# A change to a kernel

A Trainium2 kernel in raw Bass. Each change is traced through the code before it is run; then its result is given, and at the end why.

## The inputs

From the reference program:

~~~python
kernel_name = 'mk_flamingo_gated_d4_seqx_r8_4c2d30'
~~~

The reference program's inputs, by name, type and shape:

~~~text
x: float32 [16, 56, 256]
ctx_512: float32 [16, 1500, 64]
g_xattn: float32 [4]
g_ffn: float32 [4]
L0_xattn_Wq: float32 [256, 256]
L0_xattn_Wkv_expand: float32 [512, 64]
L0_xattn_Wout: float32 [256, 256]
L0_ffn_router_weight: float32 [64, 256]
L0_ffn_router_bias: float32 [64]
L0_ffn_expert_bias: float32 [64, 256]
L1_xattn_Wq: float32 [2048, 256]
L1_xattn_w_kc_q: float32 [16, 128, 192]
L1_xattn_w_kc_kv: float32 [16, 128, 64]
L1_xattn_W_qr: float32 [16, 192, 64]
L1_xattn_W_kr: float32 [16, 64, 64]
L1_xattn_Wo: float32 [256, 2048]
L1_ffn_w_gate: float32 [1024, 256]
L1_ffn_w_up: float32 [1024, 256]
L1_ffn_w_down: float32 [256, 1024]
L2_xattn_Wq: float32 [2048, 256]
L2_xattn_w_kc_q: float32 [16, 128, 192]
L2_xattn_w_kc_kv: float32 [16, 128, 64]
L2_xattn_W_qr: float32 [16, 192, 64]
L2_xattn_W_kr: float32 [16, 64, 64]
L2_xattn_Wo: float32 [256, 2048]
L2_ffn_SU_ug: float32 [256]
L2_ffn_SU_dp: float32 [1024]
L2_ffn_Wscale_ug: float32 [2048]
L2_ffn_Wscale_dp: float32 [256]
L2_ffn_W_up: float32 [1024, 256]
L2_ffn_W_gate: float32 [1024, 256]
L2_ffn_W_down: float32 [256, 1024]
L3_xattn_Wq: float32 [256, 256]
L3_xattn_Wkv_expand: float32 [512, 64]
L3_xattn_Wout: float32 [256, 256]
L3_ffn_router_w: float32 [8, 256]
L3_ffn_w_gate_up: float32 [8, 256, 1024]
L3_ffn_w_down: float32 [8, 512, 256]
L3_ffn_shared_gate_up: float32 [256, 1024]
L3_ffn_shared_down: float32 [512, 256]
~~~

## The kernel

This version passes the check below. Parts that the changes do not touch are left out, as marked.

~~~python
from contextlib import ExitStack
import numpy as np
import concourse.bass as bass
from concourse import mybir
F32 = mybir.dt.float32
F32R = mybir.dt.float32r
BF16 = mybir.dt.bfloat16
ACT = mybir.ActivationFunctionType
ALU = mybir.AluOpType
X = mybir.AxisListType.X
B, S, C = 16, 56, 256
T = B * S
# ... lines 13 to 16 left out
LK, DC = 1500, 64
NH = 16
HP = NH // 2
HD = C // NH
SK = 64
KT, KP = 12, 125
# ... lines 23 to 26 left out
SLOT_TILES = (T - NE) // 128 + NE
# ... lines 28 to 33 left out
def constants():
    def tables(length, dim):
# ... lines 36 to 60 left out
    c["later"] = np.tile(np.arange(8, dtype=np.float32), (128, 1))
# ... lines 62 to 64 left out
        self.eng, self.sem, self.n = eng, sem, 0
# ... lines 66 to 69 left out
class Arena:
    def __init__(self, nc, name, words):
        self.ctx, self.words = ExitStack(), words
        self.mem = self.ctx.enter_context(nc.sbuf_tensor(name, [128, words], F32))
        self.taken = []
    def place(self, shape, dt):
        elements = int(np.prod(shape[1:]))
        words = (elements * mybir.dt.size(dt) + 3) // 4
        at = 0
        for first, n in self.taken:
            if first - at >= words:
                break
            at = first + n
# ... lines 83 to 95 left out
        self.nc, self.ctx, self.stage, self.arena = nc, ctx, stage, arena
    def sb(self, name, shape, dt=F32):
        if self.arena is None:
            return self.ctx.enter_context(self.nc.sbuf_tensor(f"{self.stage}_{name}", shape, dt))
        view, where = self.arena.place(shape, dt)
        self.ctx.callback(self.arena.free, where)
        return view
    def ps(self, name, shape, dt=F32):
        return self.ctx.enter_context(self.nc.psum_tensor(f"{self.stage}_{name}", shape, dt))
    def sem(self, name):
        s = self.nc.alloc_semaphore(f"{self.stage}_{name}")
        USED.append(s)
        return s
class Weights:
    def __init__(self, nc, g, stage):
        self.ctx = ExitStack()
# ... lines 112 to 120 left out
        for part in self.zeros:
            pool.memset(part, 0.0).then_inc(self.cleared, 1)
    def load(self, sp):
        if self.zeros:
            sp.wait_ge(self.cleared, len(self.zeros))
        for dst, src in self.loads:
            sp.dma_start(dst, src).then_inc(self.came, 16)
# ... lines 128 to 136 left out
class Norm:
# ... lines 138 to 193 left out
    def vector_tile(self, dve, t):
        g, at = self.g, slice(t, t + 1)
# ... lines 196 to 208 left out
def begin(nc, g, d, ahead):
    with ExitStack() as ctx:
# ... lines 211 to 214 left out
        raw = a.sb("gates_raw", [128, 8])
# ... lines 216 to 242 left out
def causal_attention(nc, g, d, layer, weights, ahead, magnitudes=None, loads=None, loaded=True):
    gate = g.gates[0:TP, layer:layer + 1]
    NP = B // 2
    with ExitStack() as ctx:
# ... lines 247 to 257 left out
        mx = a.sb("mx", [128, 2, NH])
# ... lines 259 to 277 left out
        scores_done = a.sem("scores_done")
        shifted = a.sem("shifted")
        exp_done = a.sem("exp_done")
# ... lines 281 to 289 left out
        with nc.Block() as block:
# ... lines 291 to 318 left out
            def _(pe):
# ... lines 320 to 345 left out
                def scores(p):
                    pe.wait_ge(keys_ready, 4 * p + 4)
                    if p >= 2:
                        pe.wait_ge(shifted, p - 1)
                    for c in range(CC):
                        pe.matmul(ps_s[p % 2][:, c, :], identb[:, :], maskb[:, :, :], start=True, stop=False)
                    for e in range(2):
                        b = 2 * p + e
                        for c in range(CC):
                            last = pe.matmul(ps_s[p % 2][64 * e:64 * e + 64, c, :], qT[:, c, b * S:b * S + 64],
                                             keys[:, (4 * p + 2 * e + c) % 8, :, :], start=False, stop=True)
                    last.then_inc(scores_done, 1)
# ... lines 358 to 392 left out
            def _(act):
# ... lines 394 to 413 left out
                def exp(p):
                    act.wait_ge(shifted, p + 1)
                    act.activation(sc[:, p % 3, :, :], sc[:, p % 3, :, :], ACT.Exp).then_inc(exp_done, 1)
                def take(p):
# ... lines 418 to 424 left out
                    act.copy(oT[:, :, p * TP:(p + 1) * TP].rearrange("q c (e s) -> q c e s", e=2),
                             ps_o[:, 0:256].rearrange("q (c e s) -> q c e s", c=2, e=2)[:, :, :, 0:S]).then_inc(o_taken, 1)
# ... lines 427 to 432 left out
            def _(dve):
                norm.vector(dve)
                step = Chain(dve, chain)
                if magnitudes is not None:
                    dve.wait_ge(lanes_came, 16)
                    dve.tensor_reduce(magnitudes, lanes[:, :], X, ALU.add, apply_absolute_value=True).then_inc(lanes_summed, 1)
                def soft(p):
                    u = p % 2
                    dve.wait_ge(scores_done, p + 1)
# ... lines 442 to 445 left out
                    scores = ps_s[p % 2][:, :, :].rearrange("p c (h k) -> p (c h) k", k=SK)
                    step(dve.tensor_reduce(mx[:, u, :], scores, X, ALU.max))
                    dve.tensor_tensor(sc[:, p % 3, :, :], scores, mx[:, u, :].unsqueeze(2).to_broadcast([128, NH, SK]),
                                      ALU.subtract).then_inc(shifted, 1)
                def normalise(p):
                    u = p % 2
                    dve.wait_ge(exp_done, p + 1)
# ... lines 453 to 457 left out
                def add(p):
                    dve.wait_ge(y_done, p + 1)
                    dve.scalar_tensor_tensor(out=g.x[:, p, :], in0=ps_y[0:TP, 0:C], scalar=gate, in1=g.x[:, p, :],
                                             op0=ALU.mult, op1=ALU.add).then_inc(x_done, 1)
# ... lines 462 to 474 left out
def top8_ffn(nc, g, weights, ahead):
    E = 64
    gate = g.gates[0:TP, 4:5]
    with ExitStack() as ctx:
# ... lines 479 to 483 left out
        mx = a.sb("mx", [TP, NT])
# ... lines 485 to 494 left out
        exp_done = a.sem("exp_done")
# ... lines 496 to 502 left out
        with nc.Block() as block:
# ... lines 504 to 511 left out
            def _(pe):
# ... lines 513 to 520 left out
                for t in range(NT):
                    if t >= 2:
                        pe.wait_ge(wT_ready, t - 1)
                    pe.transpose(ps_t[0:E, t % 2, 0:TP], e[:, t, :], g.ident[0:TP, 0:TP]).then_inc(turned, 1)
# ... lines 525 to 529 left out
            def _(act):
                norm.scalar(act)
                act.wait_ge(shifted, 1)
                act.activation(e[:, :, :], e[:, :, :], ACT.Exp).then_inc(exp_done, 1)
                for t in range(NT):
                    act.wait_ge(turned, t + 1)
                    act.copy(wT[:, t, :], ps_t[0:E, t % 2, 0:TP]).then_inc(wT_ready, 1)
            @block.vector
            def _(dve):
# ... lines 539 to 545 left out
                dve.tensor_tensor(e[:, :, :], e[:, :, :], wide(mx[:, :]), ALU.subtract).then_inc(shifted, 1)
                dve.wait_ge(exp_done, 1)
# ... lines 548 to 553 left out
                dve.tensor_tensor(e[:, :, :], e[:, :, :], wide(mx[:, :]), ALU.mult).then_inc(w_ready, 1)
                step(dve.tensor_reduce(top[:, :], m8[:, :, :], X, ALU.add))
                step(dve.tensor_tensor(top[:, :], top[:, :], mx[:, :], ALU.mult))
                for t in range(NT):
# ... lines 558 to 562 left out
                    dve.scalar_tensor_tensor(out=g.x[:, t, :], in0=y[:, t, :], scalar=gate, in1=g.x[:, t, :],
                                             op0=ALU.mult, op1=ALU.add).then_inc(x_done, 1)
def wait_from(eng, sem, value):
    if not (isinstance(value, int) and value <= 0):
        eng.wait_ge(sem, value)
# ... lines 568 to 577 left out
def out_weights_scalar(act, f, fold):
    for j in range(HP):
        act.wait_ge(f["folded"], j + 1)
        act.copy(fold[:, j, :], f["ps"][:, j % 2, 0:C]).then_inc(f["taken"], 1)
def plain_weights(nc, g, d):
    w = Weights(nc, g, "q1_w")
    both = lambda name, n: [d[name].rearrange("r (j e i) -> r j e i", j=HP, e=2)[:, :, e, :] for e in range(2)]
# ... lines 585 to 592 left out
def queries_plain(nc, g, d, q, fold, w):
    IC = DQ // 2
    with ExitStack() as ctx:
# ... lines 596 to 607 left out
        with nc.Block() as block:
            @block.tensor
            def _(pe):
# ... lines 611 to 626 left out
                def fold_a(j):
# ... lines 628 to 630 left out
                    for c in range(CC):
                        for e in range(2):
                            at = (2 * c + e) * 128
# ... lines 634 to 658 left out
            def _(act):
                def take_z(j):
# ... lines 661 to 663 left out
                    act.copy(z[:, j % 2, :, :, :].rearrange("p u e n -> p (u e n)"), ps_z[0:IC, j % 2, 0:256]).then_inc(z_ready, 1)
                def take_y(j):
# ... lines 666 to 668 left out
                    act.copy(y[:, j % 2, :, :, :].rearrange("p u e n -> p (u e n)"), ps_y[:, j % 2, 0:256]).then_inc(y_ready, 1)
                def take_a(j):
                    act.wait_ge(a_done, j + 1)
                    src = ps_q[:, j % 2, :].rearrange("p (c e v n) -> p c e v n", c=CC, e=2, v=2)
                    for e in range(2):
                        last = act.copy(aw[:, j, :, e, :], src[:, :, e, e, :])
# ... lines 675 to 684 left out
                for n in range(2 * HP):
                    j, h = n // 2, n % 2
                    act.wait_ge(q_done, n + 1)
                    act.copy(q[:, j, h * HALF:(h + 1) * HALF], ps_q[:, n % 2, 0:HALF]).then_inc(q_taken, 1)
# ... lines 689 to 691 left out
def roped_weights(nc, g, d):
# ... lines 693 to 697 left out
    w.wkrT = w.put([128, HP, 2, DC], *((lambda b, e=e: b[64 * e:64 * e + 64, :, e, :], wkr[:, :, e, :]) for e in range(2)))
# ... lines 699 to 701 left out
    w.rope = w.put([128, 2, 3, S], (None, d["rope_q"]))
    return w
def queries_roped(nc, g, d, q, fold, w):
    with ExitStack() as ctx:
        a = Alloc(nc, ctx, "q2", g.arena)
        wqrT, wkrT, wcq, wq, rope = w.wqrT, w.wkrT, w.wcq, w.wq, w.rope
        wkv = a.sb("wkv", [128, NH, DC])
# ... lines 709 to 711 left out
        z = a.sb("z", [128, HP, 3, 2, 2, DC])
# ... lines 713 to 719 left out
        with nc.Block() as block:
# ... lines 721 to 725 left out
            def _(pe):
# ... lines 727 to 748 left out
                def wide(n):
# ... lines 750 to 752 left out
                    for c in range(CC):
                        at = (3 * j + t) * 128
                        last = pe.matmul(ps_g[:, n % 2, 0:HALF], G[:, c, at:at + 128], g.xnT[:, c, h * HALF:(h + 1) * HALF],
# ... lines 756 to 772 left out
            def _(act):
                for n in range(2 * HP):
                    act.wait_ge(z_done, n + 1)
                    act.copy(z[:, n // 2, :, n % 2, :, :].rearrange("p t e n -> p t (e n)"),
                             ps_q[:, n % 2, 0:3 * 128].rearrange("p (t n) -> p t n", t=3)).then_inc(z_ready, 1)
                for h in range(NH):
                    act.wait_ge(g_done, h + 1)
                    act.copy(G[:, :, h * DQ:(h + 1) * DQ], ps_g[:, h % 2, 0:CC * DQ].rearrange("p (c n) -> p c n", c=CC)).then_inc(g_ready, 1)
                norm.scalar(act)
                out_weights_scalar(act, f, fold)
                for n in range(2 * HP):
                    act.wait_ge(u_used, 3 * n + 3)
                    act.copy(q[:, n // 2, (n % 2) * HALF:(n % 2 + 1) * HALF], ps_q[:, n % 2, 0:HALF]).then_inc(q_taken, 1)
            @block.vector
            def _(dve):
                norm.vector(dve)
                for n in range(6 * HP):
                    dve.wait_ge(u_done, n + 1)
                    if n >= 2:
                        dve.wait_ge(u_used, n - 1)
                    for v in range(2):
                        dve.tensor_tensor(ur[:, n % 2, v, :].rearrange("p (b s) -> p b s", s=S),
                                          ps_g[:, n % 2, 0:HALF].rearrange("p (b s) -> p b s", s=S),
                                          rope[:, v, n % 3, :].unsqueeze(1).to_broadcast([128, B // 2, S]),
                                          ALU.mult).then_inc(u_ready, 1)
def latent_attention(nc, g, d, layer, q):
    G8 = NH * S
# ... lines 800 to 806 stand in the diff
        for r, n in ((0, 128),) if c != 3 else ((0, 64), (64, 64)):
            e = (c * 128 + r) // GH
            HALVES[e].append((c * 128 + r - e * GH, c, r, n))
    with ExitStack() as ctx:
        a = Alloc(nc, ctx, f"latent{layer}", None)
        rope = a.sb("rope", [KP, 2, KT, DC])
        raw = [a.sb(f"raw{u}", [KP, KT, DC]) for u in range(2)]
# ... lines 814 to 825 stand in the diff
        osb = a.sb("osb", [128, QTL, DC])
        psW = a.ps("psW", [128, 3, 512])
# ... lines 828 to 932 stand in the diff
                    if t == TURN_AT + 2:
                        wait_from(pe, out_taken, 2 * b)
                    to = psS[0:KP, (t if t <= TURN_AT else t + 1) % 2, :, :]
# ... lines 936 to 1048 stand in the diff
                    dve.wait_ge(rec_ready, b + 1)
                    wait_from(dve, out_turned, b)
# ... lines 1051 to 1095 stand in the diff
    gate = g.gates[0:TP, layer:layer + 1]
    with ExitStack() as ctx:
        a = Alloc(nc, ctx, f"out{layer}", g.arena)
        ps = a.ps("ps", [128, 2, 512])
        y_done, x_done, stats_done = a.sem("y_done"), a.sem("x_done"), a.sem("stats_done")
        norm = Norm(nc, a, g)
        with nc.Block() as block:
            @block.sync
            def _(sp):
                ahead.load(sp)
                ahead.wait(sp)
            @block.tensor
            def _(pe):
                for t in range(NT):
                    if t >= 2:
                        pe.wait_ge(x_done, t - 1)
                    for j in range(HP):
                        last = pe.matmul(ps[0:TP, t % 2, 0:C], q[:, j, t * TP:(t + 1) * TP], fold[:, j, :],
                                         start=(j == 0), stop=(j == HP - 1))
                    last.then_inc(y_done, 1)
                    if t >= 2:
                        norm.tensor_tile(pe, t - 2)
                norm.tensor_tile(pe, NT - 2)
# ... lines 1119 to 1128 left out
            def _(dve):
                for t in range(NT):
                    dve.wait_ge(y_done, t + 1)
                    dve.scalar_tensor_tensor(out=g.x[:, t, :], in0=ps[0:TP, t % 2, 0:C], scalar=gate, in1=g.x[:, t, :],
                                             op0=ALU.mult, op1=ALU.add).then_inc(x_done, 1)
# ... lines 1134 to 1143 left out
    ahead = following(nc, g, d)
    latent_output(nc, g, layer, g.q, g.fold, ahead)
    return ahead
def butterflies(eng, step, v, w, done, levels=(4, 2, 1)):
    src, dst = v, w
    for h in levels:
        pick = lambda t, k: t.rearrange("p (a u h) n -> p u a h n", u=2, h=h)[:, k, :, :, :]
        step(eng.tensor_tensor(pick(dst, 0), pick(src, 0), pick(src, 1), ALU.add))
        last = eng.tensor_tensor(pick(dst, 1), pick(src, 0), pick(src, 1), ALU.subtract)
# ... lines 1153 to 1156 left out
def ternary_weights(nc, g, d):
# ... lines 1158 to 1163 left out
    w.part = w.put([48, 3], (None, d["lanes"]))
    return w
def ternary_ffn(nc, g, w, ahead):
    gate = g.gates[0:TP, 5:6]
    NF = FF // 128
    with ExitStack() as ctx:
        a = Alloc(nc, ctx, "ffn1", g.arena)
        wf, had256, had128, part = w.wf, w.had256, w.had128, w.part
# ... lines 1172 to 1195 left out
        (ready, sums, w_ready, xh_done, xh_taken, xq_ready, xq_turned, xqT_ready, gu_done, silu_done, product_done, h_ready,
         h_turned, hT_ready, y_done, yq_ready, yq_turned, yqT_ready, o_done, x_done, pool_chain, chain) = (
            a.sem(n) for n in ("ready", "sums", "w_ready", "xh_done", "xh_taken", "xq_ready", "xq_turned", "xqT_ready",
                               "gu_done", "silu_done", "product_done", "h_ready", "h_turned", "hT_ready", "y_done", "yq_ready",
                               "yq_turned", "yqT_ready", "o_done", "x_done", "pool_chain", "dve_chain"))
        with nc.Block() as block:
            @block.sync
            def _(sp):
                ahead.load(sp)
                ahead.wait(sp)
            @block.gpsimd
            def _(pool):
                pool.memset(onesm[:, :], 1.0).then_inc(ready, 1)
                pool.tensor_copy(identb[:, :], g.ident[:, :]).then_inc(ready, 1)
                ahead.clear(pool)
                step = Chain(pool, pool_chain)
# ... lines 1212 to 1216 left out
            def _(pe):
                pe.wait_ge(ready, 3)
                pe.matmul(ps_gu[:, 0, 0:3], onesm[0:48, :], part[:, :], start=True, stop=True).then_inc(sums, 1)
# ... lines 1220 to 1246 left out
                def turn_h(t):
# ... lines 1248 to 1251 left out
                    for k in range(NF):
                        last = pe.transpose(ps_t[:, k // 4, (k % 4) * TP:(k % 4 + 1) * TP], h2[:, t % 2, k * 128:(k + 1) * 128],
                                            g.ident[0:TP, 0:TP])
# ... lines 1255 to 1291 left out
            def _(act):
                for t in range(NT):
                    act.wait_ge(xh_done, t + 1)
                    act.copy(xh[:, t, :], ps_y[0:TP, t % 2, 0:C]).then_inc(xh_taken, 1)
# ... lines 1296 to 1305 left out
                def take_h(t):
# ... lines 1307 to 1309 left out
                    act.copy(hT[:, :, :].rearrange("p (u k) n -> p u (k n)", u=2), ps_t[:, :, 0:4 * TP]).then_inc(hT_ready, 1)
                def take_quantised(t):
# ... lines 1312 to 1314 left out
                    act.copy(yqT[:, :, :].rearrange("p k n -> p (k n)"), ps_t[:, 0, :].bitcast(BF16)[:, 0:NF * TP]).then_inc(yqT_ready, 1)
# ... lines 1316 to 1325 left out
            def _(dve):
                step = Chain(dve, chain)
                dve.tensor_scalar(part[:, :], part[:, :], g.magnitudes[:, :], None, ALU.mult).then_inc(ready, 1)
                dve.wait_ge(sums, 1)
                step(dve.tensor_scalar(ws[:, :], ps_gu[:, 0, 0:3], 1.0 / (FF * C), 1e-5, ALU.mult, ALU.max))
                step(dve.reciprocal(rws[:, :], ws[:, :]))
                def quantise_weights(m):
                    step(dve.tensor_scalar(wf[:, m, :], wf[:, m, :], rws[:, m:m + 1], 1.0, ALU.mult, ALU.min))
                    step(dve.tensor_scalar(wf[:, m, :], wf[:, m, :], -1.0, ROUND, ALU.max, ALU.add))
                    dve.tensor_scalar(wb[:, m, :], wf[:, m, :], -ROUND, None, ALU.add).then_inc(w_ready, 1)
# ... lines 1336 to 1347 left out
                dve.tensor_scalar(xq[:, :, :], xh[:, :, :], ROUND, -ROUND, ALU.add, ALU.add).then_inc(xq_ready, 1)
# ... lines 1349 to 1353 left out
                def product(t):
# ... lines 1355 to 1364 left out
                def quantise(t, between):
                    at = slice(t, t + 1)
# ... lines 1367 to 1378 left out
                    dve.tensor_scalar(yq[:, :], wide, -ROUND, None, ALU.add).then_inc(yq_ready, 1)
                def add(t):
                    dve.wait_ge(o_done, t + 1)
                    dve.scalar_tensor_tensor(out=g.x[:, t, :], in0=ps_t[0:TP, 1, 0:C], scalar=s2[:, t:t + 1], in1=g.x[:, t, :],
                                             op0=ALU.mult, op1=ALU.add).then_inc(x_done, 1)
# ... lines 1384 to 1406 left out
def hadamard_ffn(nc, g, weights, ahead):
    gate = g.gates[0:TP, 6:7]
    NF = FF // 128
    with ExitStack() as ctx:
# ... lines 1411 to 1421 left out
        (had_ready, wd_ready, fold_done, fold_ready, xr_done, xr_ready, u_done, g_done, s_ready, h_ready, y_done, x_done,
         pool_chain, chain) = (a.sem(n) for n in ("had_ready", "wd_ready", "fold_done", "fold_ready", "xr_done", "xr_ready",
                                                  "u_done", "g_done", "s_ready", "h_ready", "y_done", "x_done", "pool_chain", "dve_chain"))
        with nc.Block() as block:
# ... lines 1426 to 1468 left out
            def _(act):
                for n in range(4):
                    m, h = n // 2, n % 2
                    act.wait_ge(xr_done, n + 1)
                    act.copy(xr[:, m, h * HALF:(h + 1) * HALF], ps_u[:, n % 2, 0:HALF]).then_inc(xr_ready, 1)
# ... lines 1474 to 1505 left out
    w.later = w.put([128, NE], (None, d["later"]))
    w.before = w.put([TP, TP], (None, d["before"]))
# ... lines 1508 to 1517 left out
def experts_ffn(nc, g, d, weights, out):
    F4 = F3 // 128
    gate = g.gates[0:TP, 7:8]
    with ExitStack() as ctx:
        a = Alloc(nc, ctx, "ffn3", g.arena)
        rw, later, before, numbers, wsgu, wsdn = weights.rw, weights.later, weights.before, weights.numbers, weights.wsgu, weights.wsdn
        ones = a.sb("ones", [TP, TP])
# ... lines 1525 to 1527 left out
        first = a.sb("first", [TP, NT])
# ... lines 1529 to 1540 left out
        rows = a.sb("rows", [128, SLOT_TILES, C])
# ... lines 1542 to 1791 left out
        g.ident = a.sb("ident", [128, 128])
# ... lines 1793 to 1822 left out
        ahead = experts_weights(nc, g, d)
        causal_attention(nc, g, d, 3, w, ahead, loads=lambda sp: load_experts(g, d, sp), loaded=False)
# ... lines 1825 to 1830 left out
def layouts(i):
    f = lambda v: np.ascontiguousarray(v)
    r = {"x": f(i["x"].reshape(T, C)), "g_xattn": f(i["g_xattn"].reshape(1, 4)), "g_ffn": f(i["g_ffn"].reshape(1, 4))}
    first = i["ctx_512"][:, :SK].transpose(2, 0, 1)
# ... lines 1835 to 1881 left out
~~~

## The check

Each version is built for the chip and then run in the instruction-level simulator with its race detector on. The run must end, and the outputs must be finite and agree with the reference within bounds. A version can fail by a data race, a semaphore race, a deadlock, NaN or inf, wrong values, a read of memory that it has not written, or a refusal by the build. The simulator fills memory that was never written with NaN and refuses most reads of bytes that still belong to an earlier tile.

## Change 1, to the kernel above

~~~diff
--- before.py
+++ after.py
@@ -800,7 +800,8 @@
     GH = G8 // 2
     QTL = G8 // 128
     THIRD = LK // 3
-    MAX_AT = {1: 0, 2: 1, 4: 2, 5: 3, 7: 4, 8: 5, 9: 6}
+    NPAIR = B // 2
+    MAX_AT = {0: 0, 2: 1, 3: 2, 5: 3, 7: 4, 8: 5, 10: 6}
     TURN_AT = 2
     HALVES = [[], []]
     for c in range(QTL):
@@ -814,12 +815,16 @@
         turned_half = a.sb("turned_half", [KP, KT, DC])
         rows = a.sb("rows", [KP, KT, DC])
         val = [a.sb(f"val{u}", [KP, KT, DC + 1]) for u in range(2)]
-        ropeT = a.sb("ropeT", [DC, 2, LK])
-        rawT = [a.sb(f"rawT{u}", [DC, 2, LK]) for u in range(2)]
-        kA = [a.sb(f"kA{u}", [128, LK], F32R) for u in range(2)]
-        kB = [a.sb(f"kB{u}", [128, LK], F32R) for u in range(2)]
-        qA = [a.sb(f"qA{u}", [128, G8], F32R) for u in range(2)]
-        qB = [a.sb(f"qB{u}", [128, G8], F32R) for u in range(2)]
+        ropeT = a.sb("ropeT", [128, 2, LK])
+        rawT = [a.sb(f"rawT{u}", [128, 2, LK]) for u in range(2)]
+        high = a.sb("high", [128, LK], F32R)
+        kA = [a.sb(f"kA{u}", [128, LK], F32R) for u in range(3)]
+        kD = [a.sb(f"kD{u}", [128, LK], F32R) for u in range(3)]
+        qh = [a.sb(f"qh{u}", [128, GH], F32R) for u in range(2)]
+        qA = [a.sb(f"qA{u}", [128, G8], F32R) for u in range(3)]
+        qB = [a.sb(f"qB{u}", [128, GH], F32R) for u in range(3)]
+        ones = a.sb("ones", [128, 128], F32R)
+        minus = a.sb("minus", [128, GH], F32R)
         w = [a.sb(f"w{u}", [KP, G8]) for u in range(2)]
         mx = a.sb("mx", [128, 2, QTL])
         rec = a.sb("rec", [128, QTL])
@@ -828,105 +833,142 @@
         psS = a.ps("psS", [128, 2, 2, 512])
         psO = a.ps("psO", [128, 512])
         sums = psO[:, 0:QTL * (DC + 1)].rearrange("p (c n) -> p c n", n=DC + 1)
-        flat = psS[:, 1, :, :].rearrange("p h n -> p (h n)")
         spare = psS[:, :, :, :].rearrange("p u h n -> p (u h) n")
         raw_came = [a.sem(f"raw_came{u}") for u in range(2)]
         rawT_came = [a.sem(f"rawT_came{u}") for u in range(2)]
-        names = ("tables", "tablesT", "filled", "ones", "roped", "val_ready", "productT", "ropedT", "first_keys", "hi_ready", "kA_ready", "kB_ready", "qA_ready", "qB_ready",
-                 "max_scores", "max_ready", "row_turned", "row_ready", "scores_done", "exp_done", "av_done",
-                 "rec_ready", "o_ready", "out_turned", "out_taken", "pool_chain")
-        (tables, tablesT, filled, ones, roped, val_ready, productT, ropedT, first_keys, hi_ready, kA_ready, kB_ready, qA_ready, qB_ready,
-         max_scores, max_ready, row_turned, row_ready, scores_done, exp_done, av_done,
-         rec_ready, o_ready, out_turned, out_taken, pool_chain) = (a.sem(n) for n in names)
-        def each_batch(eng, body):
-            body(0, 0)
-            body(1, 1)
-            with eng.Fori(1, B // 2 - 1) as i:
-                body(2 * i, 0)
-                body(2 * i + 1, 1)
-            body(B - 2, 0)
-            body(B - 1, 1)
-        known = lambda b, n: isinstance(b, int) and b == n
+        kA_came = [a.sem(f"kA_came{u}") for u in range(3)]
+        qA_came = [a.sem(f"qA_came{u}") for u in range(3)]
+        names = ("tables", "tablesT", "filled", "marked", "roped", "val_ready", "product", "keys_roped", "high_ready", "low_ready",
+                 "qh_ready", "qB_ready", "max_scores", "max_ready", "row_turned", "row_ready", "scores_done", "exp_done", "av_done",
+                 "rec_ready", "o_ready", "out_turned", "out_taken")
+        (tables, tablesT, filled, marked, roped, val_ready, product, keys_roped, high_ready, low_ready,
+         qh_ready, qB_ready, max_scores, max_ready, row_turned, row_ready, scores_done, exp_done, av_done,
+         rec_ready, o_ready, out_turned, out_taken) = (a.sem(n) for n in names)
         part = lambda m: slice(m * THIRD, (m + 1) * THIRD)
+        set_turn = lambda b: b // 3 + 1
+        low = lambda p: rawT[p % 2][:, 1, :].bitcast(F32R)
         with nc.Block() as block:
             @block.sync
             def _(sp):
-                ctx_rows = d["ctx"].rearrange("b (p n) -> p b n", p=KP)
-                ctx_cols = d["ctx_cols"].rearrange("b (p n) -> p b n", p=DC)
-                def load_rows(b, u):
+                ctx_rows = d["ctx"].rearrange("b (p n) -> b p n", p=KP)
+                ctx_cols = d["ctx_cols"].rearrange("b (p n) -> b p n", p=DC)
+                def load_rows(b):
                     wait_from(sp, roped, b - 1)
-                    sp.dma_start(raw[u][:, :, :].rearrange("p t e -> p (t e)"),
-                                 ctx_rows[:, bass.ds(b, 1), :].rearrange("p b n -> p (b n)")).then_inc(raw_came[u], 16)
-                def load_columns(b, u):
-                    wait_from(sp, kA_ready, 3 * b - 3)
-                    for to, v, at, n in ((0, 0, 0, DC), (0, 1, DC // 2, DC // 2), (DC // 2, 1, 0, DC // 2)):
-                        sp.dma_start(rawT[u][to:to + n, v, :], ctx_cols[at:at + n, bass.ds(b, 1), :].rearrange("p b n -> p (b n)")).then_inc(rawT_came[u], 16)
-                def load(b, u):
-                    if not known(b, 0):
-                        load_rows(b, u)
-                        load_columns(b, u)
-                load_columns(0, 0)
-                sp.dma_start(ropeT[:, :, :], d["rope_kT"].rearrange("(v p) n -> p v n", v=2)).then_inc(tablesT, 16)
-                load_rows(0, 0)
+                    sp.dma_start(raw[b % 2][:, :, :].rearrange("p t e -> p (t e)"), ctx_rows[b]).then_inc(raw_came[b % 2], 16)
+                def load_pair(p):
+                    if p >= 2:
+                        sp.wait_ge(kA_came[(2 * p - 3) % 3], 48 * set_turn(2 * p - 3))
+                    for i in range(2):
+                        for to, v, at, n in ((0, 0, 0, DC), (0, 1, DC // 2, DC // 2), (DC // 2, 1, 0, DC // 2)):
+                            sp.dma_start(rawT[p % 2][i * DC + to:i * DC + to + n, v, :], ctx_cols[2 * p + i, at:at + n, :]).then_inc(rawT_came[p % 2], 16)
+                def store_keys(b):
+                    u, at = b % 3, b % 2 * DC
+                    sp.wait_ge(high_ready, b // 2 + 1)
+                    wait_from(sp, scores_done, (b - 2) * KT)
+                    sp.dma_start(kA[u][0:64, :].bitcast(F32), high[at:at + DC, :].bitcast(F32)).then_inc(kA_came[u], 16)
+                    sp.dma_start(kD[u][64:128, :].bitcast(F32), high[at:at + DC, :].bitcast(F32)).then_inc(kA_came[u], 16)
+                    sp.wait_ge(low_ready, b // 2 + 1)
+                    sp.dma_start(kA[u][64:128, :].bitcast(F32), low(b // 2)[at:at + DC, :].bitcast(F32)).then_inc(kA_came[u], 16)
+                def store_queries(b):
+                    u = b % 3
+                    sp.wait_ge(qh_ready, b + 1)
+                    for e in range(2):
+                        for r in range(2):
+                            sp.dma_start(qA[u][r * 64:r * 64 + 64, e * GH:(e + 1) * GH].bitcast(F32),
+                                         qh[b % 2][e * 64:e * 64 + 64, :].bitcast(F32)).then_inc(qA_came[u], 16)
+                load_pair(0)
+                for i in range(2):
+                    sp.dma_start(ropeT[i * DC:i * DC + DC, :, :], d["rope_kT"].rearrange("(v p) n -> p v n", v=2)).then_inc(tablesT, 16)
+                store_queries(0)
+                load_rows(0)
                 sp.dma_start(rope[:, :, :, :], d["rope_k"].rearrange("v p (t e) -> p v t e", t=KT)).then_inc(tables, 16)
-                each_batch(sp, load)
+                load_rows(1)
+                store_keys(0)
+                store_queries(1)
+                load_pair(1)
+                store_keys(1)
+                for b in range(B - 2):
+                    store_queries(b + 2)
+                    store_keys(b + 2)
+                    load_rows(b + 2)
+                    if b % 2 == 0 and b // 2 + 2 < NPAIR:
+                        load_pair(b // 2 + 2)
             @block.gpsimd
             def _(pool):
-                def rope_rows(b, u):
-                    pool.wait_ge(raw_came[u], (b // 2 if isinstance(b, int) else (b - u) // 2) * 16 + 16)
+                def rope_rows(b):
+                    pool.wait_ge(raw_came[b % 2], b // 2 * 16 + 16)
                     wait_from(pool, val_ready, b)
-                    pool.tensor_tensor(rows[:, :, :], raw[u][:, :, :], rope[:, 0, :, :], ALU.mult)
+                    pool.tensor_tensor(rows[:, :, :], raw[b % 2][:, :, :], rope[:, 0, :, :], ALU.mult)
                     for lo, hi in ((0, 32), (32, 0)):
-                        last = pool.tensor_tensor(turned_half[:, :, lo:lo + 32], raw[u][:, :, hi:hi + 32],
+                        last = pool.tensor_tensor(turned_half[:, :, lo:lo + 32], raw[b % 2][:, :, hi:hi + 32],
                                                   rope[:, 1, :, lo:lo + 32], ALU.mult)
                     last.then_inc(roped, 1)
                     pool.wait_ge(roped, b + 1)
                     wait_from(pool, av_done, b - 1)
-                    pool.tensor_tensor(val[u][:, :, 0:DC], rows[:, :, :], turned_half[:, :, :], ALU.add).then_inc(val_ready, 1)
-                def rope_keys(b, u):
-                    pool.wait_ge(rawT_came[u], (b // 2 if isinstance(b, int) else (b - u) // 2) * 48 + 48)
-                    pool.tensor_tensor(rawT[u][:, :, :], rawT[u][:, :, :], ropeT[:, :, :], ALU.mult).then_inc(productT, 1)
-                    pool.wait_ge(productT, b)
-                    pool.tensor_tensor(rawT[u][:, 0, :], rawT[u][:, 0, :], rawT[u][:, 1, :], ALU.add).then_inc(ropedT, 1)
-                def rope_batch(b, u):
-                    if known(b, 0):
-                        for v in range(2):
-                            pool.memset(kB[v][64:128, :].bitcast(F32), 0.0).then_inc(filled, 1)
-                            pool.memset(qB[v][64:128, :].bitcast(F32), 0.0).then_inc(filled, 1)
-                        pool.wait_ge(filled, 4)
-                        for v in range(2):
-                            pool.memset(kB[v][64:65, :].bitcast(F32), 1.0).then_inc(filled, 1)
-                        pool.wait_ge(filled, 6)
-                        for v in range(2):
-                            pool.memset(val[v][:, :, DC:DC + 1], 1.0).then_inc(ones, 1)
-                        pool.wait_ge(tables, 16)
-                        rope_rows(b, u)
-                        pool.wait_ge(tablesT, 16)
-                    else:
-                        rope_keys(b, u)
-                        rope_rows(b, u)
-                each_batch(pool, rope_batch)
+                    pool.tensor_tensor(val[b % 2][:, :, 0:DC], rows[:, :, :], turned_half[:, :, :], ALU.add).then_inc(val_ready, 1)
+                def rope_keys(p):
+                    u = p % 2
+                    pool.wait_ge(rawT_came[u], p // 2 * 96 + 96)
+                    for m in range(3):
+                        pool.tensor_tensor(rawT[u][:, :, part(m)], rawT[u][:, :, part(m)], ropeT[:, :, part(m)], ALU.mult).then_inc(product, 1)
+                    for m in range(3):
+                        pool.wait_ge(product, 3 * p + m + 1)
+                        pool.tensor_tensor(rawT[u][:, 0, part(m)], rawT[u][:, 0, part(m)], rawT[u][:, 1, part(m)], ALU.add).then_inc(keys_roped, 1)
+                def low_keys(p):
+                    pool.wait_ge(high_ready, p + 1)
+                    pool.tensor_tensor(low(p), rawT[p % 2][:, 0, :], high[:, :].bitcast(F32), ALU.subtract).then_inc(low_ready, 1)
+                def low_queries(b):
+                    pool.wait_ge(qh_ready, b + 1)
+                    wait_from(pool, scores_done, (b - 2) * KT)
+                    pool.tensor_tensor(qB[b % 3][:, :].rearrange("p (j s) -> p j s", s=S), q[:, :, b * S:(b + 1) * S],
+                                       qh[b % 2][:, :].bitcast(F32).rearrange("p (j s) -> p j s", s=S), ALU.subtract).then_inc(qB_ready, 1)
+                pool.memset(ones[:, :].bitcast(F32), 0.0).then_inc(filled, 1)
+                pool.memset(minus[:, :].bitcast(F32), 0.0).then_inc(filled, 1)
+                for u in range(2):
+                    pool.memset(val[u][:, :, DC:DC + 1], 1.0).then_inc(filled, 1)
+                pool.wait_ge(filled, 4)
+                for r in (0, 64):
+                    pool.memset(ones[r:r + 1, :].bitcast(F32), 1.0).then_inc(marked, 1)
+                pool.wait_ge(marked, 2)
+                pool.wait_ge(low_ready, 1)
+                low_queries(0)
+                pool.wait_ge(tables, 16)
+                rope_rows(0)
+                low_queries(1)
+                pool.wait_ge(tablesT, 32)
+                rope_keys(1)
+                for b in range(B - 1):
+                    if b + 2 < B:
+                        low_queries(b + 2)
+                        if b % 2 == 0:
+                            low_keys(b // 2 + 1)
+                    rope_rows(b + 1)
+                    if b % 2 == 1 and (b + 3) // 2 < NPAIR:
+                        rope_keys((b + 3) // 2)
             @block.tensor
             def _(pe):
-                def score_for_max(b, u, j, alone=False):
+                def score_for_max(b, j, alone=False):
+                    u, at = b % 3, slice(j * 128, (j + 1) * 128)
                     if j == 0:
-                        pe.wait_ge(kA_ready, 3 * b + 3)
-                        pe.wait_ge(qA_ready, 2 * b + 2)
+                        pe.wait_ge(kA_came[u], 48 * set_turn(b))
+                        pe.wait_ge(qA_came[u], 64 * set_turn(b))
                     wait_from(pe, max_ready, b * QTL + j - (1 if alone and j else 0))
-                    for m in range(3):
-                        last = pe.matmul((spare if alone and j % 2 else psW)[:, m, 0:THIRD], qA[u][:, j * 128:(j + 1) * 128], kA[u][:, part(m)],
-                                         start=True, stop=True)
-                    last.then_inc(max_scores, 1)
-                def turn_maxima(b, u):
+                    to = spare if alone and j % 2 else psW
+                    pe.matmul(to[:, 0, 0:THIRD], qA[u][0:64, at], kA[u][0:64, part(0)], start=True, stop=True, tile_position=(0, 0))
+                    pe.matmul(to[:, 1, 0:THIRD], qA[u][64:128, at], kD[u][64:128, part(1)], start=True, stop=True, tile_position=(64, 0))
+                    pe.matmul(to[:, 2, 0:THIRD], qA[u][0:64, at], kA[u][0:64, part(2)], start=True, stop=True,
+                              tile_position=(0, 0)).then_inc(max_scores, 1)
+                def turn_maxima(b):
                     pe.wait_ge(max_ready, b * QTL + QTL)
-                    for j in range(QTL):
-                        last = pe.transpose(flat[0:1, j * 128:(j + 1) * 128], mx[:, u, j:j + 1], g.ident[:, :])
+                    for h, n, first in ((0, 4, 0), (1, 4, 3)):
+                        for i in range(n):
+                            last = pe.transpose(psS[0:1, 1, h, i * 128:(i + 1) * 128], mx[:, b % 2, first + i:first + i + 1], g.ident[:, :])
                     last.then_inc(row_turned, 1)
-                def scores(b, u, t):
+                def scores(b, t):
+                    u = b % 3
                     if t == 0:
-                        pe.wait_ge(filled, 6)
+                        pe.wait_ge(marked, 2)
                         pe.wait_ge(row_ready, 2 * b + 2)
-                        pe.wait_ge(kB_ready, b + 1)
                         pe.wait_ge(qB_ready, b + 1)
                     if t == TURN_AT + 1:
                         pe.wait_ge(exp_done, b * KT + t)
@@ -936,113 +978,92 @@
                     at = slice(t * KP, (t + 1) * KP)
                     for h in range(2):
                         pe.matmul(to[:, h, 0:GH], kA[u][:, at], qA[u][:, h * GH:(h + 1) * GH], start=True, stop=False)
-                        last = pe.matmul(to[:, h, 0:GH], kB[u][:, at], qB[u][:, h * GH:(h + 1) * GH], start=False, stop=True)
-                    last.then_inc(scores_done, 1)
-                def attend(b, u, t):
+                    pe.matmul(to[:, 0, 0:GH], kA[u][0:64, at], qB[u][0:64, :], start=False, stop=False, tile_position=(0, 0))
+                    pe.matmul(to[:, 1, 0:GH], kD[u][64:128, at], qB[u][64:128, :], start=False, stop=False, tile_position=(64, 0))
+                    pe.matmul(to[:, 0, 0:GH], ones[0:32, 0:KP], minus[0:32, :], start=False, stop=True, tile_position=(0, 0))
+                    pe.matmul(to[:, 1, 0:GH], ones[64:96, 0:KP], minus[64:96, :], start=False, stop=True, tile_position=(64, 0)).then_inc(scores_done, 1)
+                def attend(b, t):
                     pe.wait_ge(exp_done, b * KT + t + 1)
                     if t == 0:
                         pe.wait_ge(val_ready, b + 1)
-                        pe.wait_ge(ones, 2)
                         wait_from(pe, o_ready, b)
                     for c in range(QTL):
                         for r in range(0, 128, 32):
-                            last = pe.matmul(sums[r:r + 32, c, :], w[t % 2][:, c * 128 + r:c * 128 + r + 32], val[u][:, t, :],
+                            last = pe.matmul(sums[r:r + 32, c, :], w[t % 2][:, c * 128 + r:c * 128 + r + 32], val[b % 2][:, t, :],
                                              start=(t == 0 and c == 0), stop=(t == KT - 1), tile_position=(0, r), skip_group_check=True)
                     if t == KT - 1:
                         last.then_inc(av_done, 1)
                 def turn_output(b):
-                    pe.wait_ge(ones, 2)
                     pe.wait_ge(o_ready, b + 1)
                     for e in range(2):
                         for at, c, r, n in HALVES[e]:
                             last = pe.transpose(psS[0:DC, 1, e, at:at + n], osb[r:r + n, c, :], g.ident[r:r + n, r:r + n])
                     last.then_inc(out_turned, 1)
-                def batch(b, u):
-                    ahead = not known(b, B - 1)
+                for j in range(QTL):
+                    score_for_max(0, j, alone=True)
+                turn_maxima(0)
+                for b in range(B):
                     for t in range(KT):
-                        scores(b, u, t)
+                        scores(b, t)
                         if t >= 1:
-                            attend(b, u, t - 1)
-                        if t == TURN_AT and not known(b, 0):
+                            attend(b, t - 1)
+                        if t == TURN_AT and b:
                             turn_output(b - 1)
-                        if ahead and t in MAX_AT:
-                            score_for_max(b + 1, 1 - u, MAX_AT[t])
-                    if ahead:
-                        turn_maxima(b + 1, 1 - u)
-                    attend(b, u, KT - 1)
-                for j in range(QTL):
-                    score_for_max(0, 0, j, alone=True)
-                turn_maxima(0, 0)
-                each_batch(pe, batch)
+                        if b + 1 < B and t in MAX_AT:
+                            score_for_max(b + 1, MAX_AT[t])
+                    if b + 1 < B:
+                        turn_maxima(b + 1)
+                    attend(b, KT - 1)
                 turn_output(B - 1)
             @block.scalar
             def _(act):
-                def copy_keys(b, u):
-                    act.wait_ge(kA_ready, 3 * b + 3)
-                    wait_from(act, scores_done, (b - 1) * KT)
-                    act.copy(kB[u][0:64, :], kA[u][0:64, :].bitcast(F32)).then_inc(kB_ready, 1)
-                def take_maxima(b, u):
+                def high_keys(p):
+                    act.wait_ge(keys_roped, 3 * p + 3)
+                    if p:
+                        act.wait_ge(kA_came[(2 * p - 1) % 3], 48 * set_turn(2 * p - 1))
+                        act.wait_ge(low_ready, p)
+                    act.copy(high[:, :], rawT[p % 2][:, 0, :]).then_inc(high_ready, 1)
+                def high_queries(b):
+                    if b >= 2:
+                        act.wait_ge(qA_came[(b - 2) % 3], 64 * set_turn(b - 2))
+                        act.wait_ge(qB_ready, b - 1)
+                    act.copy(qh[b % 2][:, :].rearrange("p (j s) -> p j s", s=S), q[:, :, b * S:(b + 1) * S]).then_inc(qh_ready, 1)
+                def take_maxima(b):
                     act.wait_ge(row_turned, b + 1)
                     act.wait_ge(filled, 4)
-                    act.mul(qB[u][64:65, 0:512], flat[0:1, 0:512], -1.0).then_inc(row_ready, 1)
-                def spread_queries(b, u):
-                    wait_from(act, scores_done, (b - 1) * KT)
-                    for r in range(2):
-                        last = act.copy(qA[u][r * 64:r * 64 + 64, GH:G8].rearrange("p (j s) -> p j s", s=S), q[64:128, :, bass.ds(b * S, S)])
-                    last.then_inc(qA_ready, 1)
+                    act.mul(minus[0:1, :], psS[0:1, 1, 0, 0:GH], -1.0).then_inc(row_ready, 1)
                 def take_output(b):
                     act.wait_ge(out_turned, b + 1)
-                    act.copy(q[0:64, :, bass.ds(b * S, S)], psS[0:DC, 1, 0, 0:GH].rearrange("p (j s) -> p j s", s=S)).then_inc(out_taken, 1)
-                def exp(b, u, t):
+                    act.copy(q[0:64, :, b * S:(b + 1) * S], psS[0:DC, 1, 0, 0:GH].rearrange("p (j s) -> p j s", s=S)).then_inc(out_taken, 1)
+                def exp(b, t):
                     act.wait_ge(scores_done, b * KT + t + 1)
                     act.activation(w[t % 2][:, :].rearrange("p (h n) -> p h n", h=2), psS[0:KP, (t if t <= TURN_AT else t + 1) % 2, :, 0:GH],
                                    ACT.Exp).then_inc(exp_done, 1)
-                def batch(b, u):
-                    ahead = not known(b, B - 1)
+                high_queries(0)
+                high_queries(1)
+                high_keys(0)
+                take_maxima(0)
+                for b in range(B):
                     for t in range(KT):
-                        exp(b, u, t)
-                        if ahead and t == 0:
-                            spread_queries(b + 1, 1 - u)
-                        if t == TURN_AT + 1 and not known(b, 0):
+                        exp(b, t)
+                        if t == 0 and b + 2 < B:
+                            high_queries(b + 2)
+                        if t == 1 and b % 2 == 0 and b + 2 < B:
+                            high_keys(b // 2 + 1)
+                        if t == TURN_AT + 1 and b:
                             take_output(b - 1)
-                        if ahead and t == TURN_AT + 3:
-                            copy_keys(b + 1, 1 - u)
-                    if ahead:
-                        take_maxima(b + 1, 1 - u)
-                spread_queries(0, 0)
-                copy_keys(0, 0)
-                take_maxima(0, 0)
-                each_batch(act, batch)
+                    if b + 1 < B:
+                        take_maxima(b + 1)
                 take_output(B - 1)
             @block.vector
             def _(dve):
-                def split_keys(b, u, m):
-                    if m == 0:
-                        wait_from(dve, ropedT, b)
-                        wait_from(dve, kB_ready, b - 1)
-                    wait_from(dve, scores_done, (b - 2) * KT + (m + 1) * KT // 3)
-                    dve.tensor_copy(kA[u][0:64, part(m)], rawT[u][:, 0, part(m)]).then_inc(hi_ready, 1)
-                    dve.wait_ge(hi_ready, 3 * b + m + 1)
-                    dve.tensor_tensor(kA[u][64:128, part(m)], rawT[u][:, 0, part(m)], kA[u][0:64, part(m)].bitcast(F32), ALU.subtract).then_inc(kA_ready, 1)
-                def spread_queries(b, u):
-                    wait_from(dve, scores_done, (b - 1) * KT)
-                    for r in range(2):
-                        last = dve.tensor_copy(qA[u][r * 64:r * 64 + 64, 0:GH].rearrange("p (j s) -> p j s", s=S), q[0:64, :, bass.ds(b * S, S)])
-                    last.then_inc(qA_ready, 1)
-                def split_queries(b, u):
-                    dve.wait_ge(qA_ready, 2 * b + 2)
-                    for e in range(2):
-                        hi = qA[u][e * 64:e * 64 + 64, e * GH:(e + 1) * GH].rearrange("p (j s) -> p j s", s=S)
-                        last = dve.tensor_tensor(qB[u][0:64, e * GH:(e + 1) * GH].rearrange("p (j s) -> p j s", s=S),
-                                                 q[e * 64:e * 64 + 64, :, bass.ds(b * S, S)], hi.bitcast(F32), ALU.subtract)
-                    last.then_inc(qB_ready, 1)
-                def maximum(b, u, j, alone=False):
+                def maximum(b, j, alone=False):
                     dve.wait_ge(max_scores, b * QTL + j + 1)
-                    dve.tensor_reduce(mx[:, u, j:j + 1], (spare if alone and j % 2 else psW)[:, 0:3, 0:THIRD], mybir.AxisListType.XY, ALU.max).then_inc(max_ready, 1)
-                def take_maxima(b, u):
+                    dve.tensor_reduce(mx[:, b % 2, j:j + 1], (spare if alone and j % 2 else psW)[:, 0:3, 0:THIRD], mybir.AxisListType.XY, ALU.max).then_inc(max_ready, 1)
+                def take_maxima(b):
                     dve.wait_ge(row_turned, b + 1)
                     dve.wait_ge(filled, 4)
-                    dve.tensor_scalar(qB[u][64:65, 512:G8], flat[0:1, 512:G8], -1.0, None, ALU.mult).then_inc(row_ready, 1)
+                    dve.tensor_scalar(minus[64:65, :], psS[0:1, 1, 1, 64:64 + GH], -1.0, None, ALU.mult).then_inc(row_ready, 1)
                 def normalise(b):
                     dve.wait_ge(av_done, b + 1)
                     dve.reciprocal(rec[:, :], sums[:, :, DC]).then_inc(rec_ready, 1)
@@ -1051,45 +1072,29 @@
                     dve.tensor_tensor(osb[:, :, :], sums[:, :, 0:DC], rec[:, :].unsqueeze(2).to_broadcast([128, QTL, DC]), ALU.mult).then_inc(o_ready, 1)
                 def take_output(b):
                     dve.wait_ge(out_turned, b + 1)
-                    dve.tensor_copy(q[64:128, :, bass.ds(b * S, S)], psS[0:DC, 1, 1, 0:GH].rearrange("p (j s) -> p j s", s=S)).then_inc(out_taken, 1)
-                def batch(b, u):
-                    first = known(b, 0)
-                    ahead = not known(b, B - 1)
-                    later = ahead and not known(b, B - 2)
-                    if ahead:
-                        if first:
-                            split_keys(b + 1, 1 - u, 0)
-                            split_keys(b + 1, 1 - u, 1)
-                        split_keys(b + 1, 1 - u, 2)
-                        spread_queries(b + 1, 1 - u)
-                    if not first:
+                    dve.tensor_copy(q[64:128, :, b * S:(b + 1) * S], psS[0:DC, 1, 1, 0:GH].rearrange("p (j s) -> p j s", s=S)).then_inc(out_taken, 1)
+                dve.wait_ge(rawT_came[0], 96)
+                dve.wait_ge(tablesT, 32)
+                for m in range(3):
+                    dve.tensor_tensor(rawT[0][:, :, part(m)], rawT[0][:, :, part(m)], ropeT[:, :, part(m)], ALU.mult).then_inc(product, 1)
+                for m in range(3):
+                    dve.wait_ge(product, m + 1)
+                    dve.tensor_tensor(rawT[0][:, 0, part(m)], rawT[0][:, 0, part(m)], rawT[0][:, 1, part(m)], ALU.add).then_inc(keys_roped, 1)
+                dve.wait_ge(high_ready, 1)
+                dve.tensor_tensor(low(0), rawT[0][:, 0, :], high[:, :].bitcast(F32), ALU.subtract).then_inc(low_ready, 1)
+                for j in range(QTL):
+                    maximum(0, j, alone=True)
+                take_maxima(0)
+                for b in range(B):
+                    if b:
                         normalise(b - 1)
                     for j in range(QTL):
-                        if ahead:
-                            maximum(b + 1, 1 - u, j)
-                        if j == 1 and not first:
+                        if b + 1 < B:
+                            maximum(b + 1, j)
+                        if j == 1 and b:
                             take_output(b - 1)
-                        if ahead and j == 3:
-                            split_queries(b + 1, 1 - u)
-                    if later:
-                        split_keys(b + 2, u, 0)
-                        split_keys(b + 2, u, 1)
-                    if ahead:
-                        take_maxima(b + 1, 1 - u)
-                dve.wait_ge(rawT_came[0], 48)
-                dve.wait_ge(tablesT, 16)
-                dve.tensor_tensor(rawT[0][:, :, :], rawT[0][:, :, :], ropeT[:, :, :], ALU.mult).then_inc(first_keys, 1)
-                dve.wait_ge(first_keys, 1)
-                dve.tensor_tensor(rawT[0][:, 0, :], rawT[0][:, 0, :], rawT[0][:, 1, :], ALU.add).then_inc(first_keys, 1)
-                dve.wait_ge(first_keys, 2)
-                for m in range(3):
-                    split_keys(0, 0, m)
-                spread_queries(0, 0)
-                for j in range(QTL):
-                    maximum(0, 0, j, alone=True)
-                split_queries(0, 0)
-                take_maxima(0, 0)
-                each_batch(dve, batch)
+                    if b + 1 < B:
+                        take_maxima(b + 1)
                 normalise(B - 1)
                 take_output(B - 1)
 def latent_output(nc, g, layer, q, fold, ahead):
~~~

### Trace

1. The hunks in order.
   - Hunk 1: `NPAIR` = 8; `MAX_AT` puts maxima 0..6 at t = 0, 2, 3, 5, 7, 8, 10.
   - Hunk 2: `ropeT` and `rawT` grow to 128 partitions and hold batch pairs. `high` is single; `kA`, `kD`, `qA` and `qB` are triple; `qh` is double; `ones` and `minus` are single.
   - Hunk 3: semaphores `kA_came[3]`, `qA_came[3]`, `product`, `keys_roped`, `high_ready`, `low_ready`, `qh_ready`, `marked`. Fori is replaced by full unrolling. DMAs now place keys and queries, Pool computes low parts, and PE uses row tiles.
   - Hunk 4: PE, ACT and DVE bodies, including the maxima row now held in `minus`.
   - Hunk 5: DVE computes only pair 0's keys, the maxima and the outputs.

2. Space. Bytes per partition: rope 6144, raw 6144, turned_half and rows 6144, val 6240, ropeT 12000, rawT 24000, high 6000, kA and kD 36000, qh 3584, qA 10752, qB 5376, ones 512, minus 1792, w 7168, the small ones 1876. The sum is 133732, about 25 KB more than before. Visible globals (`g.x` 8192, `q` 28672, `fold` 8192, `xnT` about 7168) give roughly 186 KB against about 208 KB. Whether the arena is live here is left out, so the total cannot be formed. This stays a risk. PSUM is unchanged: 3 + 4 + 1 banks.

3. Key layout. `kA` holds high at rows 0..63 and low at 64..127; `kD[64:128]` holds high. `qA` repeats `qh` half e in both row halves. The full matmul gives (high + low)·qh, and the row tiles add high·`qB[0:64]` to h=0 and high·`qB[64:128]` to h=1. `qB` is `q - qh` with e on the partitions, so each half matches. The old product had the same three terms. The maxima now omit low keys, which only shifts the softmax offset slightly, and that offset cancels.

4. The maxima row. `turn_maxima` puts chunks 0..3 in bank h=0 and chunks 3..6 in h=1. Query 448 is chunk 3, offset 64, so `64:64 + GH` is columns 64..511. `minus` is zeroed whole and `ones` has rows 0 and 64 at 1. The K=32 matmuls read rows 0..31 and 64..95, all written. PE waits `marked` 2, and Pool reaches that only after `filled` 4, which also covers the ones column of `val`.

5. `minus` is single: can `take_maxima(b+1)` overwrite it while `scores(b, 11)` reads? Both writers wait `row_turned` b+2, which sits on a transpose issued after `scores(b, 11)`. The Trainium skill's TensorE page says matmuls start and complete in program order. Closed.

6. Row tiles and banks. The PSUM page warns about different row tiles in one bank. In `score_for_max`, banks 0 and 2 take tile (0,0) and bank 1 always takes (64,0). In `scores`, to[:,0] takes only (0,0) and to[:,1] only (64,0), after a full-array start. No bank is shared by two partial row tiles at once. The start matmul covers all 448 columns and the last one stops each group.

7. psS reuse. At t=3 the target is u=0, guarded by `exp_done` b*KT+3. `turn_output` at t=2 writes u=1 after `attend(b, 1)` waited for exp 1. t=4 waits `out_taken` 2b. `turn_maxima` writes u=1 after `attend(b, 10)` waited `exp_done` b*KT+11, while exp 11 reads u=0. The next t=0 waits both `row_ready` increments, and ACT's follows exp 11.

8. `rawT` reuse: `load_pair(p)` waits only for batch 2p-3. Does batch 2p-4's low-key DMA still read? For p=2, `store_queries(2)` waits `qh_ready` 3. ACT issues `high_queries(2)` after exp(0,0), so `scores(0, 0)` ran, and PE had passed `kA_came[0]` ≥ 48. For p=3 (loop b=2), `store_keys(4)` waits `scores_done` 24, which includes batch 1, during which and before which PE passed the waits for batches 2 and 1. Closed.

9. `high` is single. `high_keys(1)` waits `kA_came[1]` ≥ 48 and `low_ready` 1. Batch 0's DMAs are covered because ACT is past exp(0,1). For p=2 at b=2, it waits `kA_came[0]` ≥ 96 (batch 3), and batch 2 is covered by exp(2,1).

10. Triple sets. `store_keys(3)` waits `scores_done` 12, so batch 0's readers are finished. `store_queries(3)` waits only `qh_ready` 4. Is `qA[0]` still being read? `high_queries(3)` follows exp(1,0), which waited `scores_done` 13. Closed. `low_queries(3)` waits 12 itself. `qh[0]` is rewritten by `high_queries(2)` after `qA_came[0]` 64 and `qB_ready` 1.

11. Semaphore counts. Three key DMAs make 48, four query DMAs 64, six column DMAs 96, two table DMAs 32. Each turn of a set's semaphore is issued only after PE or ACT passed the previous one, by steps 8 to 10. `product` and `keys_roped` have two producers, DVE for pair 0 and Pool later. Could Pool's increments meet DVE's waits? Pool does `wait_ge(low_ready, 1)` first, and DVE raises that after its last product and rope. Closed.

12. Deadlock walk, start. ACT makes qh 0 and 1, then waits `keys_roped` 3 from DVE. SP's `store_keys(0)` gets `high_ready` 1, then `low_ready` 1 from DVE. `load_pair(1)` feeds `rope_keys(1)`. `low_queries(0)` is before it, so `qB_ready` 1 and PE's first scores proceed.

13. Middle, b=4. ACT `high_keys(3)` needs `kA_came` of batch 5 (SP loop 3) and `keys_roped` 12 from Pool iteration 3, after `rope_rows(4)`, which needs `av_done` 3, from batch 2. `load_pair(3)` came in SP loop 2. SP's `store_keys(6)` needs `high_ready` 4 and `low_ready` 4, then Pool goes on to `rope_rows(5)`, whose rows SP loaded in loop 3. No cycle. At the end, loop b=13 stores batch 15, Pool's `(13+3)//2` = 8 is excluded, and loop 11 ropes pair 7.

14. DVE against PE with the new `MAX_AT`: maximum 1 comes from t=2, after `turn_output`. DVE then runs `take_output` and maximum 2 is scored at t=3 with `max_ready` for j=1 already given. The t=4 `out_taken` is satisfied. In the alone case j=5 uses `spare` bank 2, read before `turn_maxima` by `max_ready` 7.

15. Operands. Pool touches SBUF only. `q` columns of batch b are read by ACT and Pool before `qB_ready`/`qA_came`, which PE needs before output b exists. F32R operands filled through F32 DMA carry already rounded bytes from `high`, `low` and `qh`. Whether the builder objects to such a DMA or to Pool writing F32R, the Trainium skill does not say; the old memsets through `bitcast(F32)` are the nearest printed form.

16. Weighing. No ordering or arithmetic fault was found. The riskiest new access is `load_pair` overwriting `rawT`, closed by `qh_ready` at first and `scores_done` later. What remains is unseen space and builder rules on F32R. The forecast is a pass, with a build refusal as the main alternative.

Verdict before the run: it passes the check (chance of passing: 76 in 100).

### Result

The version passed the check. It also gave the right result on a Trainium2 chip.

## Why change 1 passed

A near version failed with a data race:

~~~text
RaceCondition: Serialization hazard (Pool instruction with Q7 core 0 writing SBUF partitions 64-79 then Pool instruction with Q7 core 4 writing SBUF partitions 64-79): the earlier instruction is Pool instruction #48 and engine Pool is only synchronized with Pool instructions through #46 when the current instruction issues; two Q7 cores both reading, or both writing, the same 16 SBUF partitions at the same time can corrupt data and hang the Pool engine (seen on trn2 hardware). Make the Pool engine wait for the earlier instruction's completion before it issues the current one.
Earlier instruction:
[cut]
~~~

From that version to this one:

~~~diff
--- before.py
+++ after.py
@@ -930,4 +930,5 @@
                 for r in (0, 64):
                     pool.memset(ones[r:r + 1, :].bitcast(F32), 1.0).then_inc(marked, 1)
+                pool.wait_ge(marked, 2)
                 pool.wait_ge(low_ready, 1)
                 low_queries(0)
@@ -1037,5 +1038,4 @@
                 def exp(b, t):
                     act.wait_ge(scores_done, b * KT + t + 1)
-                    wait_from(act, av_done, b if t < 2 else 0)
                     act.activation(w[t % 2][:, :].rearrange("p (h n) -> p h n", h=2), psS[0:KP, (t if t <= TURN_AT else t + 1) % 2, :, 0:GH],
                                    ACT.Exp).then_inc(exp_done, 1)
~~~

The riskiest place is Pool's start-up. `pool.memset(ones[r:r + 1, :].bitcast(F32), 1.0)` with r = 64 uses one partition. Pool's Q7 cores count from the operand's start, so core 0 writes partitions 64-79's group. The next compute is `low_queries(0)`, whose output `qB[0]` starts at partition 0 and spans 128, so core 4 writes partitions 64-79.

Without the added line, Pool waits only on `low_ready` (DVE), `qh_ready` (ACT) and earlier on `filled` 4. None of these follows the `marked` memsets, and `wait_from(pool, scores_done, ...)` is skipped for b = 0. The message fits: synchronized through #46, likely the last `filled` memset, with #48 likely the r = 64 memset and `low_queries(0)` the later one.

`pool.wait_ge(marked, 2)` makes both memsets complete first. The deciding rule is the message's: two cores must not write the same 16 partitions together. The Trainium skill's GPSIMD page supports it, since consecutive Pool instructions are no barrier between cores. The bytes differ (`ones` against `qB`), so no data dependence would reveal the hazard.

The trace in hindsight. The forecast was right. Steps 5 to 10 decided it, closing the reuse of `minus`, `rawT`, `high` and the triple sets with named waits. The weakness is an omission: step 4 cites `marked` only for PE's reads, and no step compares the Q7 cores of neighbouring Pool instructions, where the near version failed. The result settles the two open doubts of steps 2 and 15: the space fits, and F32R through F32 DMA and Pool writes is accepted. Step 2's space doubt rested on left-out lines.

To carry over. When a change adds Pool instructions on a narrow slice starting above partition 0 next to full-width ones, count the cores from each start partition and require a completion wait between them, even where the tensors differ.
